# A change to a kernel

A Trainium2 kernel in raw Bass. Each change is traced through the code before it is run; then its result is given, and at the end why.

## The inputs

From the reference program:

~~~python
kernel_name = 'mk_conv_seq_d2_conv_nchw96_r4_490bd8'
~~~

The reference program's inputs, by name, type and shape:

~~~text
x: float32 [4, 24, 64, 64]
L0_conv_rpb_table: float32 [225, 3]
L0_conv_qkv_w: float32 [72, 24]
L0_conv_qkv_b: float32 [72]
L0_conv_proj_w: float32 [24, 24]
L0_conv_proj_b: float32 [24]
L0_conv_norm1_g: float32 [24]
L0_conv_norm1_b: float32 [24]
L0_conv_norm2_g: float32 [24]
L0_conv_norm2_b: float32 [24]
L0_conv_pin_w: float32 [126, 24]
L0_conv_dw_w: float32 [126, 1, 3, 3]
L0_conv_pout_w: float32 [24, 63]
L1_conv_w1: float32 [24, 24]
L1_conv_b1: float32 [24]
L1_conv_g1: float32 [24]
L1_conv_be1: float32 [24]
L1_conv_m1: float32 [24]
L1_conv_v1: float32 [24]
L1_conv_wg: float32 [48, 48]
L1_conv_bg: float32 [48]
L1_conv_gg: float32 [48]
L1_conv_beg: float32 [48]
L1_conv_mg: float32 [48]
L1_conv_vg: float32 [48]
L1_conv_w2: float32 [24, 48]
L1_conv_b2: float32 [24]
L1_conv_g2: float32 [24]
L1_conv_be2: float32 [24]
L1_conv_m2: float32 [24]
L1_conv_v2: float32 [24]
L1_conv_wf1: float32 [96, 24]
L1_conv_bf1: float32 [96]
L1_conv_wf2: float32 [24, 96]
L1_conv_bf2: float32 [24]
~~~

## The kernel

This version passes the check below. Parts that the changes do not touch are left out, as marked.

~~~python
from contextlib import ExitStack
import concourse.bass as bass
from concourse import mybir
F32 = mybir.dt.float32
F32R = mybir.dt.float32r
ALU = mybir.AluOpType
ACT = mybir.ActivationFunctionType
AX = mybir.AxisListType
B, C, H, W = 4, 24, 64, 64
NT = H * W
WS, SHIFT = 8, 4
NH, HD = 3, 8
HID = 63
BC = B * C
G2 = 2 * C
F4 = 4 * C
CH = 512
NCH = NT // CH
WT = WS * WS
NREG = 4
# ... lines 21 to 26 stand in the diff
PACK = {
    "eye": (128, 128), "wq": (KX, 128), "wk": (KX, 128), "wv": (KX, BC), "scales": (128, 4),
# ... lines 29 to 35 stand in the diff
PACK_AT, _at = {}, 0
for _name, (_r, _c) in PACK.items():
    PACK_AT[_name] = _at
    _at += _c
# ... lines 40 to 50 stand in the diff
        def sem(name):
            return ctx.enter_context(nc.semaphore(name))
        psum = ctx.enter_context(nc.psum_tensor("psum", [128, 8 * 512], F32))
        def bank(n, cols=512):
            return psum[:, 512 * n:512 * n + cols]
        pk = sb(ctx, "pk", [128, PACK_W])
        x1 = sb(ctx, "x1", [BC, H, W])
        small = sb(ctx, "small", [128, 16])
        wca = sb(ctx, "wca", [C * TA, 128])
        wcb = sb(ctx, "wcb", [C * TB, 128])
        sta = sb(ctx, "sta", [C * TA, 2, NT])
        stb = sb(ctx, "stb", [C * TB, 2, NT])
        def wt(name, c0=0, c1=None):
            r, c = PACK[name]
            a = PACK_AT[name]
            return pk[0:r, a + c0:a + (c if c1 is None else c1)]
        def vec(n):
            return wt("vecs", n, n + 1)
        stacked = [sta[0:BC, 0, :], stb[0:BC, 0, :]]
        att = ExitStack()
        xin = sb(att, "xin", [KX, NT])
        xtok = sb(att, "xtok", [128, NCH, GR * C])
        biasr = sb(att, "biasr", [128, 2, 2, NH * WT], F32R)
        posr = sb(att, "posr", [128, 128], F32R)
        cen = sb(att, "cen", [128, 2, GR, C])
        cen2 = sb(att, "cen2", [128, 2, GR, C])
        sqr = sb(att, "sqr", [128, 2, GR, C])
        sums = sb(att, "sums", [128, 2, GR])
        squares = sb(att, "squares", [128, 2, GR])
        var = sb(att, "var", [128, 2, GR])
        rstd = sb(att, "rstd", [128, 2, GR])
# ... lines 82 to 88 stand in the diff
        val = sb(att, "val", [128, 2, WS // 2, 2, 3, VW])
        diff = sb(att, "diff", [128, 2, 2, 2 * NH * WT])
        mx = sb(att, "mx", [128, 2, 2 * NH])
        pt = sb(att, "pt", [128, 2, 768])
        rz = sb(att, "rz", [128, 2, 12, 2])
        ot = sb(att, "ot", [128, 2, 2, 12, 16])
        mt = sb(att, "mt", [BC + 1, CH])
        x1s = sb(att, "x1s", [BC, 2, 8, W])
        att.close()
        late = ExitStack()
        gated = sb(late, "gated", [128, 2, NT])
        gel = sb(late, "gel", [64, 4, CH])
        x2 = sb(late, "x2", [BC, NT])
        hmin = sb(late, "hmin", [BC, 2, W])
        hpart = sb(late, "hpart", [BC, 2, 2, W])
        wmin = sb(late, "wmin", [BC, H, 2])
        near = sb(late, "near", [BC, 2, 8, W])
# ... lines 106 to 111 left out
        first_x_in, x_in, channels_in, rows_in = (sem(n) for n in ("first_x_in", "x_in", "channels_in", "rows_in"))
        first_in, bias_in, weights_in = sem("first_in"), sem("bias_in"), sem("weights_in")
        zeroed = sem("zeroed")
        bias_high, bias_ready = sem("bias_high"), sem("bias_ready")
        roots_ready, folding, folded = sem("roots_ready"), sem("folding"), sem("folded")
        shift_made, shift_ready = sem("shift_made"), sem("shift_ready")
        sum_ready, cen_ready, sqr_ready, ssq_ready, var_ready, rstd_ready, xhat_ready, xs_turned, xs_ready = (
            sem(n) for n in ("sum_ready", "cen_ready", "sqr_ready", "ssq_ready", "var_ready", "rstd_ready",
                             "xhat_ready", "xs_turned", "xs_ready"))
        rows_ready = sem("rows_ready")
# ... lines 122 to 127 stand in the diff
        q_made, k_made, stq_ready, kmv_ready = (sem(n) for n in ("q_made", "k_made", "stq_ready", "kmv_ready"))
        v0_made, v1_made, val_ready = sem("v0_made"), sem("v1_made"), sem("val_ready")
        scores_made, max_ready, diff_ready, turned, probs_ready, mixed = (
# ... lines 131 to 137 stand in the diff
        hpart_ready, hmin_ready = sem("hpart_ready"), sem("hmin_ready")
        near_ready, xj_ready, wg_made, gg_ready = (
            sem(n) for n in ("near_ready", "xj_ready", "wg_made", "gg_ready"))
        w2_made, x3_ready, wf1_made, gf_ready, wf2_made, yo_ready = (
            sem(n) for n in ("w2_made", "x3_ready", "wf1_made", "gf_ready", "wf2_made", "yo_ready"))
# ... lines 143 to 149 stand in the diff
            if isinstance(count, int) and count <= 0:
                return
# ... lines 152 to 171 stand in the diff
            tokens = xtok[:, :, :].rearrange("p m n -> p (m n)")
            two = 2 * GR * C
            p0, p1, p2, p3 = PACK_LOADS
            sp.dma_start(tokens[:, 0:two], xt[:, 0:two]).then_inc(first_x_in, 16)
            sp.dma_start(pk[:, p0:p1], pack[:, p0:p1]).then_inc(first_in, 16)
            sp.dma_start(xin[BC:KX, :], feat).then_inc(rows_in, 16)
            sp.dma_start(pk[:, p1:p2], pack[:, p1:p2]).then_inc(bias_in, 16)
# ... lines 179 to 216 stand in the diff
                for p in range(2):
                    own, other = slice(G2 * p, G2 * p + G2), slice(G2 * (1 - p), G2 * (1 - p) + G2)
                    sp.dma_start(chunk(stacked[p], c)[other], xj[own, c % 2, :]).then_inc(xj_in[c % 2], 16)
            place_xj(1)
            for c in range(NCH):
                if c + 2 < NCH:
                    place_xj(c + 2)
                sp.wait_ge(yo_ready, c + 1)
                sp.dma_start(out_rows[:, c * CH:(c + 1) * CH], yo[:, c % 2, :]).then_inc(stored[c % 2], 16)
            for par in range(2):
                sp.wait_ge(stored[par], 16 * NCH // 2)
        @block.gpsimd
# ... lines 229 to 236 stand in the diff
            for x in range(2):
                l = g.memset(blocks[64 * x:64 * x + 64, :, 2 * 2 * HD + x:2 * 2 * HD + x + 1], 1.0)
            l.then_inc(zeroed, 1)
            pool.wait_ge(zeroed, 2)
# ... lines 241 to 258 stand in the diff
                if isinstance(m, int) and m == 0:
                    g.tensor_copy(x1[:, H - SHIFT:H, :], x1s[:, par, 0:SHIFT])
                    g.tensor_copy(x1[:, 0:8 - SHIFT, :], x1s[:, par, SHIFT:8]).then_inc(x1_ready, 1)
                else:
# ... lines 263 to 272 stand in the diff
                if first:
                    root(0, m + 3, var_ready, rstd_ready)
                if second:
                    second_norm(i - 1, par)
                if before:
                    keep_x1(m - 1, 1 - par)
            step(0, 0, before=False, second=False)
            step(0, 1, second=False)
            with pool.Fori(1, 3) as i:
                step(i, 0)
                step(i, 1)
# ... lines 284 to 291 stand in the diff
                if isinstance(c, int) and c == 2:
                    pool.wait_ge(wg_made, 2)
                else:
                    wait(pool, xj_in[par], 32 * (i - 1 + par))
                g.tensor_tensor(xj[:, par, :], chunk(stacked[0], c), near[:, par].rearrange("p r w -> p (r w)"),
                                ALU.subtract).then_inc(xj_ready, 1)
            sub_near(0, 1)
            sub_near(1, 0)
# ... lines 300 to 304 left out
        def _(pe):
            mm = nc.tensor.matmul
            def make_qk(m, par):
# ... lines 308 to 310 left out
                mm(bank(6), wt("wq"), xs[:, par, :], start=True, stop=True).then_inc(q_made, 1)
                mm(bank(7), wt("wk"), xs[:, par, :], start=True, stop=True).then_inc(k_made, 1)
            def make_v(m, par):
                for odd, (free, made) in enumerate(((stq_ready, v0_made), (kmv_ready, v1_made))):
                    pe.wait_ge(free, m + 1)
                    for w in range(WS // 2):
                        t0 = (2 * w + odd) * WT
                        l = mm(bank(6 + odd)[0:WT, BC * w:BC * w + BC], xs[:, par, t0:t0 + WT], wt("wv"),
                               start=True, stop=True)
                    l.then_inc(made, 1)
            def turn_xhat(m):
                pe.wait_ge(xhat_ready, m + 1)
                for k in range(TOK):
                    l = nc.tensor.transpose(bank(7)[0:BC, 128 * k:128 * k + 128], xhat[:, k, :], wt("eye"))
# ... lines 325 to 333 stand in the diff
                n = WS * m + w
                if w == 0:
                    pe.wait_ge(stq_ready, m + 1)
                    pe.wait_ge(kmv_ready, m + 1)
                wait(pe, diff_ready, n - 1)
                s = bank(w % 2, 2 * NH * WT)
                mm(s, posr[:, :], biasr[:, w % 2].rearrange("k p n -> k (p n)"), start=True, stop=True)
                for p in range(2):
# ... lines 342 to 345 left out
            def turn(t, w0):
                pe.wait_ge(diff_ready, 2 * (t + 1))
                wait(pe, probs_ready, t)
                for p in range(2):
                    for k in range(3):
                        at = 384 * p + 128 * k
                        l = nc.tensor.transpose(psum[:, 1024 + at:1024 + at + 128],
                                                diff[:, (w0 // 2) % 2, p, 128 * k:128 * k + 128], wt("eye"))
                l.then_inc(turned, 1)
            def mix(m, l, par):
# ... lines 356 to 361 left out
                o = bank(4 + l // 2)
                for p in range(2):
                    for k in range(3):
                        at, src = VW * (6 * (l % 2) + 3 * p + k), 384 * p + 128 * k
                        x = mm(o[:, at:at + VW], pt[:, l % 2, src:src + 128], val[:, par, l, p, k, :],
                               start=True, stop=True)
                x.then_inc(mixed, 1)
            def turn_out(m, par):
                pe.wait_ge(ot_ready, 2 * m + 2)
                flat = ot[:, par].rearrange("k a n c -> k (a n c)")
                for k in range(4):
                    l = nc.tensor.transpose(bank(6)[0:BC, 128 * k:128 * k + 128], flat[:, BC * k:BC * k + BC],
                                            wt("eye"))
                l.then_inc(out_turned, 1)
            def project(m):
                pe.wait_ge(mt_ready, m + 1)
                src = mt[:, :].rearrange("k (t j q) -> k j t q", j=2, q=WT)
                dst = bank(6)[0:BC].rearrange("k (t e q) -> k e t q", e=2, q=WT)
                for e in range(2):
                    for j in range(2):
                        at = BC * (2 * e + j)
                        l = mm(dst[:, e], wt("wproj", at, at + BC), src[:, j], start=(j == 0), stop=(j == 1))
# ... lines 384 to 441 left out
            pe.wait_ge(folded, 1)
            pe.wait_ge(cen2_ready, 8)
            def gated_out(n):
                pe.wait_ge(gated_ready, (B - 1) * NCH + n + 1)
                wait(pe, x2_ready, n - 1)
                for p in range(2):
                    l = mm(bank(4 + n % 2)[0:BC], wt("pout", BC * p, BC * p + BC), chunk(gated[:, p, :], n),
                           start=(p == 0), stop=(p == 1))
                l.then_inc(pout_made, 1)
            def first_product(n):
                pe.wait_ge(x2_ready, n + 1)
                wait(pe, h_doubled, n - 1)
                mm(bank(6 + n % 2)[0:BC], wt("w1"), chunk(x2, n), start=True, stop=True).then_inc(w1_made, 1)
            for b in range(B):
                pe.wait_ge(edged, b + 1)
                for c in range(NCH):
                    u = NCH * b + c
                    wait(pe, gated_ready, u - 3)
                    mm(bank(u % 4), wca[:, :], chunk(sta[:, b % 2], c), start=True, stop=False)
                    mm(bank(u % 4), wcb[:, :], chunk(stb[:, b % 2], c), start=False, stop=True)\
                        .then_inc(conv_made, 1)
                    if b == B - 1 and c >= 1:
                        gated_out(c - 1)
                    if b == B - 1 and c >= 2:
                        first_product(c - 2)
            gated_out(NCH - 1)
            first_product(NCH - 2)
            first_product(NCH - 1)
            def grapher_in_first():
                for p in range(2):
                    mm(bank(p)[0:BC], wt("wgh", BC * p, BC * p + BC), chunk(stacked[0], 0), start=True, stop=False)
                pe.wait_ge(xj_ready, 1)
                for p in range(2):
                    mm(bank(p)[0:BC], wt("wgx", BC * p, BC * p + BC), xj[:, 0, :], start=False, stop=True)\
                        .then_inc(wg_made, 1)
            def grapher_in(i, par):
                pe.wait_ge(xj_in[par], 32 * (i + par))
                wait(pe, gg_ready, 2 * (2 * i + par))
                for p in range(2):
                    mm(bank(p)[0:BC], wt("wg", BC * p, BC * p + BC), chunk(stacked[p], 2 * i + par),
                       start=True, stop=True).then_inc(wg_made, 1)
            def grapher_out(c, par):
                wait(pe, x3_ready, c)
                for p in range(2):
                    pe.wait_ge(gg_ready, 2 * c + p + 1)
                    l = mm(bank(2)[0:BC], wt("w2", BC * p, BC * p + BC), gg[:, par, p, :],
                           start=(p == 0), stop=(p == 1))
                l.then_inc(w2_made, 1)
            def mlp_in(c, par):
                pe.wait_ge(x3_ready, c + 1)
                wait(pe, gf_ready, 3 * c)
                for f in range(3):
                    mm(bank(3 + f), wt("wf1", 128 * f, 128 * f + 128), x3[:, par, :], start=True, stop=True)\
                        .then_inc(wf1_made, 1)
            def mlp_out(c, par):
                wait(pe, yo_ready, c)
                for f in range(3):
                    pe.wait_ge(gf_ready, 3 * c + f + 1)
                    l = mm(bank(6)[0:BC], wt("wf2", BC * f, BC * f + BC), gf[:, par, f, :],
                           start=(f == 0), stop=(f == 2))
                l.then_inc(wf2_made, 1)
            for f in range(3):
                l = mm(bank(3)[:, f:f + 1], wt("wf1", 128 * f, 128 * f + 128), col(T2), start=True, stop=True)
            l.then_inc(shift_made, 1)
            grapher_in_first()
            pe.wait_ge(h_doubled, NCH)
# ... lines 508 to 523 left out
        def _(act):
            a = nc.scalar.activation
            def square(k, m, par, centred, done):
# ... lines 527 to 529 left out
                a(sqr[:, k], (cen2 if k else cen)[:, par], ACT.Square).then_inc(done, 1)
            def take_xs(m, par):
                act.wait_ge(xs_turned, m + 1)
                wait(act, v1_made, m - 1)
                a(xs[0:BC, par, :], bank(7)[0:BC], ACT.Identity, bias=vec(V_N1B), scale=vec(V_N1G))\
                    .then_inc(xs_ready, 1)
            def take_qk(m, par):
                act.wait_ge(q_made, m + 1)
                wait(act, scores_made, WS * (m - 1))
                for b in range(B):
                    rows = slice(32 * b, 32 * b + 32)
                    l = a(stq[rows, par, b // 2, :, 64 * (b % 2):64 * (b % 2) + 64],
                          bank(6)[rows].rearrange("p (w t) -> p w t", t=WT), ACT.Copy,
                          scale=wt("scales", 3, 4)[rows])
                l.then_inc(stq_ready, 1)
                act.wait_ge(k_made, m + 1)
                for i in range(NH):
                    base = kmv[:, par, 0, i, :]
                    dst = bass.AP(base.tensor, base.offset, [
                        base.ap[0], [2 * NH * WT, WS // 2], [NH * WT + (NH - 1 - 2 * i) * WT, 2], [1, WT]])
                    l = a(dst, bank(7).rearrange("p (w e t) -> p w e t", e=2, t=WT), ACT.Copy,
                          scale=wt("scales", i, i + 1))
                l.then_inc(kmv_ready, 1)
            def take_v(m, par):
# ... lines 554 to 556 left out
                for k, halves in enumerate(PLACES):
                    for x, (odd, i) in enumerate(halves):
                        v = bank(6 + odd)[0:WT, 0:4 * BC].rearrange("k (x j c) -> k x j c", j=2, c=C)
                        dst = val[64 * x:64 * x + 64, par, :, :, k, 0:4 * HD]\
                            .rearrange("k t p (j c) -> k (t p) j c", j=2)[:, :, :, HD * x:HD * x + HD]
                        l = a(dst, v[:, :, :, HD * i:HD * i + HD], ACT.Copy)
                l.then_inc(val_ready, 1)
            def take_out(m):
                act.wait_ge(out_turned, m + 1)
                wait(act, projected, m)
                a(mt[0:BC, :], bank(6)[0:BC], ACT.Copy).then_inc(mt_ready, 1)
# ... lines 568 to 571 left out
            def attend(m, par, coming=True, after=True, before=True, second=True):
                for l in range(4):
# ... lines 574 to 582 left out
                    if l == 2 and before:
                        take_out(m - 1)
# ... lines 585 to 592 left out
            a(col(R1), vec(V_V1), ACT.Sqrt, bias=vec(V_BNEPS))
            a(col(R2), vec(V_V2), ACT.Sqrt, bias=vec(V_BNEPS))
            a(col(RG), wt("vecs_g", 4, 5), ACT.Sqrt, bias=vec(V_BNEPS)).then_inc(roots_ready, 1)
            take_xs(0, 0)
            act.wait_ge(zeroed, 2)
            take_qk(0, 0)
            take_v(0, 0)
            take_xs(1, 1)
            exps(0, 0)
            attend(0, 0, before=False, second=False)
            attend(1, 1, second=False)
            with act.Fori(1, 3) as i:
                attend(2 * i, 0)
# ... lines 606 to 617 stand in the diff
                    a(chunk(x, n), bank(6 + n % 2)[0:BC], ACT.Identity, bias=col(T1), scale=col(S1)).then_inc(done, 1)
            act.wait_ge(folded, 1)
            for u in range(B * NCH):
                act.wait_ge(conv_made, u + 1)
                wait(act, gated_ready, u - 3)
                a(gel[:, u % 4, :], bank(u % 4)[0:64], ACT.Gelu).then_inc(gelu_ready, 1)
                c = u - (B - 1) * NCH
                if c >= 2:
                    normed(c - 2)
            normed(NCH - 2)
            normed(NCH - 1)
            def gelu_g(c, par):
                wait(act, w2_made, c - 1)
                for p in range(2):
                    act.wait_ge(wg_made, 2 * c + p + 1)
                    a(gg[:, par, p, :], bank(p)[0:BC], ACT.Gelu, bias=col(TG), scale=col(SG)).then_inc(gg_ready, 1)
            def gelu_f(c, par):
                wait(act, wf2_made, c - 1)
                for f in range(3):
                    act.wait_ge(wf1_made, 3 * c + f + 1)
                    a(gf[:, par, f, :], bank(3 + f), ACT.Gelu, bias=small[:, BF + f:BF + f + 1]).then_inc(gf_ready, 1)
# ... lines 639 to 651 left out
        def _(dve):
            v = nc.vector
            def centre(k, m, par):
                if k == 0:
                    src = (xtok[:, m, :] if isinstance(m, int) else xtok[:, bass.ds(m, 1), :].rearrange(
# ... lines 657 to 659 left out
                    summed, done, dst = sum_ready, cen_ready, cen[:, par]
                else:
                    src = bank(7)[:, 0:TOK * BC].rearrange("p (g c) -> p g c", c=C)
                    dve.wait_ge(x1_turned, m + 1)
                    if isinstance(m, int) and m >= 5:
                        dve.wait_ge(y_ready, m - 1)
                    summed, done, dst = sum2_ready, cen2_ready, cen2[:, par]
                v.tensor_reduce(sums[:, k, :], src, AX.X, ALU.add).then_inc(summed, 1)
                dve.wait_ge(summed, m + 1)
                v.scalar_tensor_tensor(dst, sums[:, k, :].unsqueeze(2).to_broadcast([128, GR, C]), -1.0 / C, src,
                                       ALU.mult, ALU.add).then_inc(done, 1)
            def variance(k, m):
                squared_, summed, done = ((sqr_ready, ssq_ready, var_ready), (sqr2_ready, ssq2_ready, var2_ready))[k]
                dve.wait_ge(squared_, m + 1)
                v.tensor_reduce(squares[:, k, :], sqr[:, k], AX.X, ALU.add).then_inc(summed, 1)
                dve.wait_ge(summed, m + 1)
                v.tensor_scalar(var[:, k, :], squares[:, k, :], 1.0 / C, LN_EPS, ALU.mult, ALU.add).then_inc(done, 1)
            def normalise(k, m, par):
                deviation = rstd[:, k, :].unsqueeze(2).to_broadcast([128, GR, C])
                if k == 0:
                    dve.wait_ge(rstd_ready, m + 1)
                    wait(dve, xs_turned, m)
                    v.tensor_tensor(xhat[:, :, :].rearrange("p k (b c) -> p (k b) c", c=C), cen[:, par],
                                    deviation, ALU.mult).then_inc(xhat_ready, 1)
                else:
                    dve.wait_ge(rstd2_ready, m + 1)
                    dve.wait_ge(gained_ready, m + 1)
                    v.tensor_tensor(cen2[:, par], gained[:, :, :], deviation, ALU.mult).then_inc(norm2_ready, 1)
            def subtract_max(m, w0):
                def by_head(w):
                    return bank(w % 2, 2 * NH * WT).rearrange("p (g k) -> p g k", k=WT)
# ... lines 691 to 694 left out
                for w in (w0, w0 + 1):
                    dve.wait_ge(max_ready, WS * m + w + 1)
                    dst = diff[:, (w0 // 2) % 2, :, NH * WT * (w % 2):NH * WT * (w % 2 + 1)]
                    v.tensor_tensor(dst.rearrange("p i (h k) -> p i h k", k=WT),
                                    by_head(w).rearrange("p (i h) k -> p i h k", i=2),
                                    mx[:, w % 2, :].rearrange("p (i h) -> p i h", i=2).unsqueeze(3)
                                    .to_broadcast([128, 2, NH, WT]), ALU.subtract).then_inc(diff_ready, 1)
            def divide(m, half, par):
                g = 2 * m + half
                dve.wait_ge(mixed, 2 * g + 2)
                o = bank(4 + half, 12 * VW).rearrange("p (n c) -> p n c", c=VW)
                v.reciprocal(rz[:, half], o[:, :, 4 * HD:4 * HD + 2]).then_inc(rz_ready, 1)
                dve.wait_ge(rz_ready, g + 1)
                wait(dve, out_turned, m - 1)
                for j in range(2):
                    rows = slice(64 * j, 64 * j + 64)
                    l = v.tensor_tensor(ot[rows, par, half].rearrange("p n (x d) -> p n x d", d=HD),
                                        o[rows, :, 2 * HD * j:2 * HD * j + 2 * HD]
                                        .rearrange("p n (x d) -> p n x d", d=HD),
                                        rz[rows, half].unsqueeze(3).to_broadcast([64, 12, 2, HD]), ALU.mult)
                l.then_inc(ot_ready, 1)
            def residual(m, par):
                dve.wait_ge(projected, m + 1)
                if isinstance(m, int) and m >= 5:
                    dve.wait_ge(x1_ready, m - 1)
                src = bank(6)[0:BC].rearrange("p (w r s) -> p w r s", r=WS, s=WS)
                add = chunk(xin[0:BC], m).rearrange("p (w r s) -> p w r s", r=WS, s=WS)
                dst = x1s[:, par]
                cut = WS - SHIFT
                v.tensor_tensor(dst[:, :, SHIFT:W - cut].rearrange("p r (w s) -> p w r s", s=WS),
                                src[:, 0:WS - 1], add[:, 0:WS - 1], ALU.add)
                v.tensor_tensor(dst[:, :, W - cut:W], src[:, WS - 1, :, 0:cut], add[:, WS - 1, :, 0:cut], ALU.add)
                v.tensor_tensor(dst[:, :, 0:SHIFT], src[:, WS - 1, :, cut:], add[:, WS - 1, :, cut:], ALU.add)\
# ... lines 728 to 731 left out
            def attend(m, par, coming=True, after=True, before=True, second=True):
# ... lines 733 to 746 left out
                if coming:
                    normalise(0, m + 2, par)
# ... lines 749 to 757 left out
                if second:
                    normalise(1, m - 2, par)
# ... lines 760 to 768 left out
            v.tensor_copy(posr[:, :], wt("posi"))
            places = [(odd, p, WT * i, WT * (NH - 1 - i if odd else i))
                      for odd in range(2) for i in range(NH) for p in range(2)]
            for odd, p, src, at in places:
                l = v.tensor_copy(biasr[0:WT, odd, p, at:at + WT], wt("rpb", src, src + WT))
            l.then_inc(bias_high, 1)
            normalise(0, 0, 0)
            variance(0, 1)
            dve.wait_ge(bias_high, 1)
            for odd, p, src, at in places:
                l = v.tensor_tensor(biasr[64:128, odd, p, at:at + WT], wt("rpb", src, src + WT),
                                    biasr[0:WT, odd, p, at:at + WT].bitcast(F32), ALU.subtract)
            l.then_inc(bias_ready, 1)
            normalise(0, 1, 1)
# ... lines 783 to 789 left out
            v.reciprocal(small[0:BC, R1:RG + 1], small[0:BC, R1:RG + 1]).then_inc(folding, 1)
            dve.wait_ge(folding, 1)
            norms = ((S1, R1, vec(V_G1), vec(V_B1), vec(V_M1), vec(V_BE1), T1),
                     (S2, R2, vec(V_G2), vec(V_B2), vec(V_M2), vec(V_BE2), T2),
                     (SG, RG, wt("vecs_g", 1, 2), wt("vecs_g", 0, 1), wt("vecs_g", 3, 4), wt("vecs_g", 2, 3), TG))
            for s, r, gain, b0, mean, beta, t in norms:
                v.tensor_tensor(col(s), col(r), gain, ALU.mult)
                l = v.tensor_tensor(col(t), b0, mean, ALU.subtract)
            l.then_inc(folding, 1)
# ... lines 799 to 806 stand in the diff
                attend(2 * i + 1, 1)
            attend(6, 0, coming=False)
            attend(7, 1, coming=False, after=False)
            centre(1, 6, 0)
            variance(1, 6)
            residual(7, 1)
# ... lines 813 to 822 stand in the diff
                        l = v.tensor_scalar(image[:, :, w:w + 1], image[:, :, w:w + 1],
                                            wt("edge", 2 * n + side, 2 * n + side + 1)[0:rows], None, ALU.mult)
                l.then_inc(edged, 1)
            def row_minima(n):
                v.tensor_reduce(wmin[:, 8 * n:8 * n + 8, :],
                                chunk(stacked[0], n).rearrange("p (r x q) -> p r q x", q=2, x=W // 2), AX.X, ALU.min)
            def parity_minima(n):
                dve.wait_ge(h_ready, n + 1)
                here = chunk(stacked[0], n)
                part = hmin if n == 0 else hpart[:, n % 2]
                v.tensor_reduce(part[:, :, :], here.rearrange("p (r q w) -> p q w r", q=2, w=W), AX.X, ALU.min)\
                    .then_inc(hpart_ready, 1)
                if n < NCH - 3:
# ... lines 836 to 840 left out
            def nearest(c, par):
                wait(dve, xj_ready, c - 1)
                for q in range(2):
                    wm = wmin[:, bass.ts(c, 8), :].rearrange("p (r q) x -> p q r x", q=2)[:, q]
                    v.tensor_tensor(near[:, par].rearrange("p (r q) (w x) -> p q r w x", q=2, x=2)[:, q],
                                    hmin[:, q, :].rearrange("p (w x) -> p w x", x=2).unsqueeze(1)
                                    .to_broadcast([BC, 4, W // 2, 2]),
                                    wm.unsqueeze(2).to_broadcast([BC, 4, W // 2, 2]), ALU.min)\
# ... lines 849 to 854 stand in the diff
            edges(0)
            for b in range(B):
                for c in range(NCH):
                    u = NCH * b + c
                    if c == NCH // 2 and b + 1 < B:
                        edges(b + 1)
                    dve.wait_ge(gelu_ready, u + 1)
                    v.tensor_tensor(gated[64 * (b % 2):64 * (b % 2) + 64, b // 2, c * CH:(c + 1) * CH],
                                    bank(u % 4)[64:128], gel[:, u % 4, :], ALU.mult).then_inc(gated_ready, 1)
                    if b == B - 1 and c >= 1:
                        second_residual(c - 1)
                    if b == B - 1 and c >= 3:
                        parity_minima(c - 3)
            second_residual(NCH - 1)
            parity_minima(NCH - 3)
            parity_minima(NCH - 2)
            parity_minima(NCH - 1)
# ... lines 872 to 876 left out
            for n in range(NCH - 3, NCH):
                row_minima(n)
            dve.wait_ge(shift_made, 1)
            v.tensor_tensor(small[:, BF:BF + 3], bank(3)[:, 0:3], wt("bf1"), ALU.add).then_inc(shift_ready, 1)
            def add_shortcut(c, par):
                dve.wait_ge(w2_made, c + 1)
                wait(dve, wf1_made, c - 1)
                v.scalar_tensor_tensor(x3[:, par, :], bank(2)[0:BC], col(S2), chunk(x2, c), ALU.mult, ALU.add)\
                    .then_inc(x3_ready, 1)
            def finish(i, par):
                dve.wait_ge(wf2_made, 2 * i + par + 1)
                wait(dve, stored[par], 16 * i)
                v.tensor_scalar(yo[:, par, :], bank(6)[0:BC], vec(V_BF2), None, ALU.add).then_inc(yo_ready, 1)
# ... lines 890 to 902 left out
    return nc
def lay_out(a):
    import numpy as np
    f = np.float32
    img, half = np.arange(B), np.arange(2)
    def blocks(w, rows=None, cols=None):
        o, n = w.shape
        m = np.zeros((B * n, B * o), f)
# ... lines 911 to 916 stand in the diff
    last_col = np.arange(W) >= W - SHIFT
    region = (2 * np.roll(last_row, WS)[:, None] + last_col[None, :]).reshape(H // WS, WS, W // WS, WS)
    region = region.transpose(0, 2, 1, 3).reshape(NT)
    feat = np.zeros((1 + NREG, NT), f)
    feat[0] = 1.0
    for r in range(NREG):
        feat[1 + r] = region == r
    qkv_w, qkv_b = a["L0_conv_qkv_w"], a["L0_conv_qkv_b"]
    p = {n: np.zeros(shape, f) for n, shape in PACK.items()}
    for b in range(B):
        rows = slice(C * b, C * b + C)
        p["wq"][rows, 32 * b:32 * b + C] = qkv_w[0:C].T
        p["wk"][rows, 32 * b:32 * b + C] = qkv_w[C:2 * C].T
        p["wv"][rows, rows] = qkv_w[2 * C:].T
        p["wq"][BC, 32 * b:32 * b + C] = qkv_b[0:C]
        p["wk"][BC, 32 * b:32 * b + C] = qkv_b[C:2 * C]
        p["wv"][BC, rows] = qkv_b[2 * C:]
# ... lines 934 to 942 left out
        for y, (odd, i) in enumerate(place for halves in PLACES for place in halves):
            at, to = 2 * C * pair + HD * y, BC * (2 * odd + j) + C * b
            p["wproj"][at:at + HD, to:to + C] = a["L0_conv_proj_w"][:, HD * i:HD * i + HD].T
        for odd in range(2):
            p["wproj"][BC, 2 * BC * odd + C * b:2 * BC * odd + C * b + C] = a["L0_conv_proj_b"]
        p["pout"][64 * j:64 * j + HID, BC * pair + C * b:BC * pair + C * b + C] = a["L0_conv_pout_w"].T
        cols = slice(BC * pair + G2 * j, BC * pair + G2 * j + G2)
        p["wgh"][rows, cols] = a["L1_conv_wg"][:, 0:C].T
        p["wgx"][rows, cols] = a["L1_conv_wg"][:, C:].T
        other = slice(G2 * (1 - pair) + C * j, G2 * (1 - pair) + C * j + C)
        p["wg"][rows, cols] = a["L1_conv_wg"][:, 0:C].T
        p["wg"][other, cols] = a["L1_conv_wg"][:, C:].T
        p["w2"][G2 * j:G2 * j + G2, BC * pair + C * b:BC * pair + C * b + C] = a["L1_conv_w2"].T
        p["wf1"][rows, F4 * b:F4 * b + F4] = a["L1_conv_wf1"].T
    y, z = np.divmod(np.arange(WT), WS)
    at = (y[:, None] - y[None, :] + WS - 1) * (2 * WS - 1) + z[:, None] - z[None, :] + WS - 1
    p["rpb"][:] = a["L0_conv_rpb_table"][at].transpose(0, 2, 1).reshape(WT, NH * WT)
# ... lines 960 to 963 left out
                   "L1_conv_be2", "L1_conv_m2", "L1_conv_v2", "L1_conv_bf2"]
    for n, name in enumerate(per_channel):
        p["vecs"][:, n] = np.tile(a[name], B)
    p["gain2"][:], p["shift2"][:] = a["L0_conv_norm2_g"], a["L0_conv_norm2_b"]
    p["vecs"][:, V_BNEPS] = BN_EPS
    for n, name in enumerate(["bg", "gg", "beg", "mg", "vg"]):
        p["vecs_g"][:, n] = np.tile(a["L1_conv_" + name], 2)
    p["bf1"][:] = np.tile(a["L1_conv_bf1"], B).reshape(3, 128).T
# ... lines 972 to 988 stand in the diff
    tokens = x.reshape(BC, NT // 128, 128).transpose(2, 1, 0).reshape(128, -1)
    return {"xw": np.ascontiguousarray(x), "xt": np.ascontiguousarray(tokens), "feat": feat, "pack": pack}
def kernel(**inputs):
    import numpy as np
    import concourse.bacc as bacc
    from concourse.bass_utils import run_bass_kernel_spmd
    arrays = lay_out({name: np.asarray(value) for name, value in inputs.items()})
    nc = bacc.Bacc("TRN2", target_bir_lowering=False, num_devices=1)
    args = [nc.dram_tensor(n, v.shape, F32, kind="ExternalInput").ap() for n, v in arrays.items()]
    out = nc.dram_tensor("out", (B, C, H, W), F32, kind="ExternalOutput").ap()
    build(nc, *args, out)
    return run_bass_kernel_spmd(nc, [arrays], core_ids=[0]).results[0]["out"]
~~~

## The check

Each version is built for the chip and then run in the instruction-level simulator with its race detector on. The run must end, and the outputs must be finite and agree with the reference within bounds. A version can fail by a data race, a semaphore race, a deadlock, NaN or inf, wrong values, a read of memory that it has not written, or a refusal by the build. The simulator fills memory that was never written with NaN and refuses most reads of bytes that still belong to an earlier tile. The race detector takes semaphore waits and drains, with what follows from them, as order. Queue order serves between TensorE's matmuls and transposes, except in the row-tile case below; on another engine it does not order a compute instruction's write after an earlier compute instruction's read, whatever the distance. It also counts as data races, when nothing orders them, two engines on one PSUM bank and 32-partition quadrant, reads included; two matmuls from different row tiles of one tiling mode into one bank and quadrant; and two Pool instructions in which different Q7 cores both read or both write the same 16 partitions, the cores being counted from each operand's start partition. A wait on an engine's compute instruction covers its earlier compute instructions. Most reads of SBUF or PSUM bytes last written under another tensor's name are refused, padding included.

## Change 1, to the kernel above

~~~diff
--- before.py
+++ after.py
@@ -21,6 +21,7 @@
 KX = BC + 1 + NREG
 TOK = CH // 128
 GR = TOK * B
+TAP_RUNS = (((0, 0, 3), (3, 3, 2)), ((0, 6, 3), (3, 5, 1)))
 TA, TB = 5, 4
 MASKED = -100.0
 LN_EPS, BN_EPS = 1e-5, 1e-5
@@ -29,7 +30,7 @@
     "vecs": (BC, 15), "vecs_g": (BC, 5),
     "rpb": (WT, NH * WT), "posi": (128, 128),
     "wproj": (BC + 1, 4 * BC), "gain2": (128, C), "shift2": (128, C), "edge": (C * TA, 4),
-    "bf1": (128, 3), "pin": (C * TA, 128), "dwa": (C * TA, 128), "dwb": (C * TB, 128),
+    "bf1": (128, 3), "pina": (C * TA, 128), "pinb": (C * TB, 128), "dwa": (C * TA, 128), "dwb": (C * TB, 128),
     "pout": (128, 2 * BC), "w1": (BC, BC), "wg": (BC, 2 * BC), "wgh": (BC, 2 * BC), "wgx": (BC, 2 * BC),
     "w2": (BC, 2 * BC), "wf1": (BC, B * F4), "wf2": (128, 3 * BC),
 }
@@ -40,11 +41,12 @@
 PACK_W = _at
 PACK_LOADS = (0, PACK_AT["rpb"], PACK_AT["wproj"], PACK_W)
 (V_N1G, V_N1B, V_B1, V_G1, V_BE1, V_M1, V_V1, V_B2, V_G2, V_BE2, V_M2, V_V2, V_BF2, V_BNEPS) = range(14)
+PAD = 128
 EARLY = (H - SHIFT - 2 * WS) * W * C // NT
 PLACES = (((0, 0), (0, 1)), ((0, 2), (1, 2)), ((1, 1), (1, 0)))
 VW = 2 * 2 * HD + 2
 def build(nc, xw, xt, feat, pack, out):
-    scratch = nc.dram_tensor("scratch", [B, C * NT], F32, kind="Internal").ap()
+    scratch = nc.dram_tensor("scratch", [B, PAD + C * NT + PAD], F32, kind="Internal").ap()
     with ExitStack() as ctx:
         def sb(stack, name, shape, dt=F32):
             return stack.enter_context(nc.sbuf_tensor(name, shape, dt))
@@ -82,7 +84,7 @@
         power = sb(att, "power", [128, GR])
         xhat = sb(att, "xhat", [128, TOK, BC])
         gained = sb(att, "gained", [128, GR, C])
-        ytok = sb(att, "ytok", [128, 2, GR, C])
+        ytok = sb(att, "ytok", [128, 2, B, TOK * C])
         xs = sb(att, "xs", [KX, 2, CH])
         stq = sb(att, "stq", [128, 2, 2, WS, 128])
         kmv = sb(att, "kmv", [128, 2, WS, NH, WT])
@@ -122,6 +124,8 @@
         x1_turned, sum2_ready, cen2_ready, sqr2_ready, ssq2_ready, var2_ready, rstd2_ready = (
             sem(n) for n in ("x1_turned", "sum2_ready", "cen2_ready", "sqr2_ready", "ssq2_ready", "var2_ready",
                              "rstd2_ready"))
+        last_root, last_rstd, last_norm, last_y = (
+            sem(n) for n in ("last_root", "last_rstd", "last_norm", "last_y"))
         gained_ready, norm2_ready, y_ready = sem("gained_ready"), sem("norm2_ready"), sem("y_ready")
         wrap_stored = sem("wrap_stored")
         y_stored = [sem(f"y_stored{par}") for par in range(2)]
@@ -131,7 +135,8 @@
             sem(n) for n in ("scores_made", "max_ready", "diff_ready", "turned", "probs_ready", "mixed"))
         rz_ready, ot_ready, out_turned, mt_ready, projected, x1s_ready, x1_ready = (
             sem(n) for n in ("rz_ready", "ot_ready", "out_turned", "mt_ready", "projected", "x1s_ready", "x1_ready"))
-        borders, stack_in, edged = sem("borders"), [sem(f"stack_in{j}") for j in range(2)], sem("edged")
+        bordered = sem("bordered")
+        pads_in, stack_in, edged = sem("pads_in"), [sem(f"stack_in{j}") for j in range(2)], sem("edged")
         conv_made, gelu_ready, gated_ready = sem("conv_made"), sem("gelu_ready"), sem("gated_ready")
         pout_made, x2_ready, w1_made, h_ready = sem("pout_made"), sem("x2_ready"), sem("w1_made"), sem("h_ready")
         h_doubled = sem("h_doubled")
@@ -143,7 +148,7 @@
         xj_in = [sem(f"xj_in{par}") for par in range(2)]
         stored = [sem(f"stored{par}") for par in range(2)]
         S1, T1, S2, T2, SG, TG, BF = 0, 1, 2, 3, 4, 5, 6
-        R1, R2, RG = 9, 10, 11
+        R1, R2, RG, ROOT = 9, 10, 11, 12
         def col(n, rows=BC):
             return small[0:rows, n:n + 1]
         def wait(eng, s, count):
@@ -152,20 +157,21 @@
             eng.wait_ge(s, count)
         def chunk(buf, n):
             return buf[:, bass.ts(n, CH)]
-        def tap_range(t):
-            off = (t // 3 - 1) * W + t % 3 - 1
-            return max(0, -off), max(0, off), NT - abs(off)
+        def shift_of(par):
+            shift = wt("shift2").unsqueeze(1).unsqueeze(1).to_broadcast([128, TOK, B, C])
+            return (ytok[:, par].rearrange("p b (k c) -> p k b c", c=C),
+                    cen2[:, par].rearrange("p (k b) c -> p k b c", b=B), shift)
+        RUNS = tuple((stack, k, t, n) for stack, runs in zip((sta, stb), TAP_RUNS) for k, t, n in runs)
         def y_count(m):
-            return 16 * B * (m // 2 + 2)
-        def load_copies(queue, b, taps, c0, c1):
-            src = scratch[b].rearrange("(c n) -> c n", c=C)
-            for t in taps:
-                stack, k = (sta, t) if t < TA else (stb, t - TA)
-                d0, s0, n = tap_range(t)
-                queue.dma_start(stack[C * k + c0:C * k + c1, b % 2, d0:d0 + n], src[c0:c1, s0:s0 + n])\
-                    .then_inc(stack_in[b % 2], 16)
+            return 16 * (m // 2 + 2)
+        def load_copies(queue, b, runs, c0, c1):
+            for stack, k, t, n in runs:
+                src = scratch[b]
+                off = PAD + (t // 3 - 1) * W + t % 3 - 1 + c0 * NT
+                src = bass.AP(src.tensor, src.offset + off, [[NT, c1 - c0], [1, n], [1, NT]])
+                queue.dma_start(stack[C * k + n * c0:C * k + n * c1, b % 2, :], src).then_inc(stack_in[b % 2], 16)
         def stack_count(b):
-            return 16 * (TA + TB) * (b // 2 + 1 + (b % 2 == 0))
+            return 16 * len(RUNS) * (b // 2 + 1 + (b % 2 == 0))
         block = ctx.enter_context(nc.Block())
         @block.sync
         def _(sp):
@@ -179,38 +185,43 @@
             sp.dma_start(tokens[:, two:], xt[:, two:]).then_inc(x_in, 16)
             sp.dma_start(pk[:, p2:p3], pack[:, p2:p3]).then_inc(weights_in, 16)
             sp.dma_start(xin[0:BC, :], xw).then_inc(channels_in, 16)
+            sp.dma_start(bass.AP(scratch.tensor, 0, [[2 * PAD + C * NT, B], [PAD + C * NT, 2], [1, PAD]]),
+                         feat[0:1, 0:2 * B * PAD].rearrange("o (b e n) -> (o b) e n", b=B, e=2))\
+                .then_inc(pads_in, 16)
             def store_y(m, par):
-                sp.wait_ge(y_ready, m + 1)
+                if isinstance(m, int) and m == NCH - 1:
+                    sp.wait_ge(last_y, 1)
+                else:
+                    sp.wait_ge(y_ready, m + 1)
                 at = (8 * m - SHIFT) * W
-                parts = [(0, TOK, at, y_stored[par])]
+                parts = [(slice(0, 128), at, y_stored[par])]
                 if isinstance(m, int) and m == 0:
-                    parts = [(0, TOK // 2, NT + at, wrap_stored), (TOK // 2, TOK // 2, 0, y_stored[par])]
-                for k0, k, token, done in parts:
+                    parts = [(slice(0, 64), NT + at, wrap_stored), (slice(64, 128), 0, y_stored[par])]
+                for own, token, done in parts:
                     if done is not wrap_stored and len(parts) > 1:
-                        sp.wait_ge(wrap_stored, 16 * B)
-                    for b in range(B):
-                        dst = scratch[b].rearrange("(t c) -> t c", c=C)[bass.ds(token, 128 * k), :]
-                        sp.dma_start(dst.rearrange("(k p) c -> p k c", p=128),
-                                     ytok[:, par].rearrange("p (k b) c -> p k b c", b=B)[:, k0:k0 + k, b, :])\
-                            .then_inc(done, 16)
+                        sp.wait_ge(wrap_stored, 16)
+                    count = TOK * (own.stop - own.start)
+                    dst = scratch[:, PAD:PAD + C * NT].rearrange("b (t c) -> b t c", c=C)[:, bass.ds(token, count), :]
+                    sp.dma_start(dst.rearrange("b (p k) c -> p b (k c)", k=TOK), ytok[own, par])\
+                        .then_inc(done, 16)
             store_y(0, 0)
             store_y(1, 1)
             with sp.Fori(1, 3) as i:
                 store_y(2 * i, 0)
                 store_y(2 * i + 1, 1)
-            sp.wait_ge(borders, 1)
+            sp.wait_ge(pads_in, 16)
             for m in (4, 5):
                 sp.wait_ge(y_stored[m % 2], y_count(m))
-            load_copies(sp, 0, range(TA + TB), 0, EARLY)
+            load_copies(sp, 0, RUNS, 0, EARLY)
             store_y(6, 0)
             store_y(7, 1)
             for m in (6, 7):
                 sp.wait_ge(y_stored[m % 2], y_count(m))
-            load_copies(sp, 0, range(TA), EARLY, C)
+            load_copies(sp, 0, RUNS[:2], EARLY, C)
             for b in range(1, B):
                 if b >= 2:
                     sp.wait_ge(conv_made, NCH * (b - 1))
-                load_copies(sp, b, range(TA + TB), 0, C)
+                load_copies(sp, b, RUNS, 0, C)
             out_rows = out.rearrange("b c h w -> (b c) (h w)")
             def place_xj(c):
                 sp.wait_ge(xj_ready, c + 1)
@@ -229,8 +240,8 @@
         def _(pool):
             g = nc.gpsimd
             g.memset(stq[:], 0.0)
-            g.memset(power[:], -0.5).then_inc(y_stored[0], 16 * B)
-            g.memset(mt[:], 1.0).then_inc(y_stored[1], 16 * B)
+            g.memset(power[:], -0.5).then_inc(y_stored[0], 16)
+            g.memset(mt[:], 1.0).then_inc(y_stored[1], 16)
             g.memset(val[:], 0.0).then_inc(zeroed, 1)
             pool.wait_ge(zeroed, 1)
             blocks = val[:, :, :, :, :, :].rearrange("k a t p n c -> k (a t p n) c")
@@ -241,18 +252,18 @@
             def root(k, n, varied, done):
                 pool.wait_ge(varied, n)
                 g.tensor_tensor(rstd[:, k, :], var[:, k, :], power[:, :], ALU.pow).then_inc(done, 1)
-            def second_norm(i, par):
-                m = 2 * i + par
+            def with_gain(m, par):
                 pool.wait_ge(cen2_ready, m + 1)
                 g.tensor_tensor(gained[:, :, :], cen2[:, par],
                                 wt("gain2").unsqueeze(1).to_broadcast([128, GR, C]), ALU.mult)\
                     .then_inc(gained_ready, 1)
+            def second_norm(i, par):
+                m = 2 * i + par
+                with_gain(m, par)
                 root(1, m + 1, var2_ready, rstd2_ready)
                 pool.wait_ge(norm2_ready, m + 1)
-                pool.wait_ge(y_stored[par], 16 * B * (i + 1))
-                g.tensor_tensor(ytok[:, par], cen2[:, par],
-                                wt("shift2").unsqueeze(1).to_broadcast([128, GR, C]), ALU.add)\
-                    .then_inc(y_ready, 1)
+                pool.wait_ge(y_stored[par], 16 * (i + 1))
+                g.tensor_tensor(*shift_of(par), ALU.add).then_inc(y_ready, 1)
             def keep_x1(m, par):
                 pool.wait_ge(x1s_ready, m + 1)
                 r0 = 8 * m - SHIFT
@@ -263,10 +274,6 @@
                     g.tensor_copy(x1[:, bass.ds(r0, 8), :], x1s[:, par]).then_inc(x1_ready, 1)
             root(0, 1, var_ready, rstd_ready)
             root(0, 2, var_ready, rstd_ready)
-            for stack in (sta, stb):
-                g.memset(stack[:, :, 0:W + 1], 0.0)
-                l = g.memset(stack[:, :, NT - W - 1:NT], 0.0)
-            l.then_inc(borders, 1)
             pool.wait_ge(weights_in, 16)
             def step(i, par, first=True, before=True, second=True):
                 m = 2 * i + par
@@ -284,8 +291,8 @@
             step(3, 0, first=False)
             step(3, 1, first=False)
             second_norm(3, 0)
+            with_gain(7, 1)
             keep_x1(7, 1)
-            second_norm(3, 1)
             def sub_near(i, par):
                 c = 2 * i + par
                 pool.wait_ge(near_ready, 2 * (c + 1))
@@ -325,9 +332,9 @@
                 l.then_inc(xs_turned, 1)
             def turn_x1(m, par):
                 pe.wait_ge(x1s_ready, m + 1)
-                rows = x1s[:, par].rearrange("k r w -> k (r w)")
+                rows = x1s[:, par].rearrange("b r w -> b (r w)").rearrange("b (p k) -> b k p", k=TOK)
                 for k in range(TOK):
-                    l = nc.tensor.transpose(bank(7)[:, BC * k:BC * k + BC], rows[:, 128 * k:128 * k + 128],
+                    l = nc.tensor.transpose(bank(7)[:, BC * k:BC * k + BC], rows[:, k, :],
                                             wt("eye", 0, BC)[0:BC])
                 l.then_inc(x1_turned, 1)
             def scores(m, w, par):
@@ -606,12 +613,16 @@
                 attend(2 * i + 1, 1)
             attend(6, 0, coming=False)
             attend(7, 1, coming=False, after=False)
+            take_out(7)
             square(1, 6, 0, cen2_ready, sqr2_ready)
-            take_out(7)
+            a(small[0:BC, ROOT:ROOT + 1], vec(V_BNEPS), ACT.Sqrt)
             square(1, 7, 1, cen2_ready, sqr2_ready)
+            act.wait_ge(var2_ready, NCH)
+            act.wait_ge(rstd2_ready, NCH - 1)
+            a(rstd[:, 1, :], var[:, 1, :], ACT.Sqrt).then_inc(last_root, 1)
             for m in (6, 7):
                 act.wait_ge(y_stored[m % 2], y_count(m))
-            load_copies(act, 0, range(TA, TA + TB), EARLY, C)
+            load_copies(act, 0, RUNS[2:], EARLY, C)
             def normed(n):
                 act.wait_ge(w1_made, n + 1)
                 for x, done in zip(stacked, (h_ready, h_doubled)):
@@ -799,8 +810,8 @@
             dve.wait_ge(folding, 2)
             for s, r, gain, b0, mean, beta, t in norms:
                 l = v.scalar_tensor_tensor(col(t), col(t), col(s), beta, ALU.mult, ALU.add)
-            v.tensor_tensor(wca[:, :], wt("pin"), wt("dwa"), ALU.mult)
-            v.tensor_tensor(wcb[:, :], wt("pin")[0:C * TB], wt("dwb"), ALU.mult).then_inc(folded, 1)
+            v.tensor_tensor(wca[:, :], wt("pina"), wt("dwa"), ALU.mult)
+            v.tensor_tensor(wcb[:, :], wt("pinb"), wt("dwb"), ALU.mult).then_inc(folded, 1)
             attend(1, 1, second=False)
             with dve.Fori(1, 3) as i:
                 attend(2 * i, 0)
@@ -813,10 +824,21 @@
             normalise(1, 6, 0)
             centre(1, 7, 1)
             variance(1, 7)
-            normalise(1, 7, 1)
+            dve.wait_ge(last_root, 1)
+            v.reciprocal(rstd[:, 1, :], rstd[:, 1, :]).then_inc(last_rstd, 1)
+            dve.wait_ge(last_rstd, 1)
+            dve.wait_ge(gained_ready, NCH)
+            v.tensor_tensor(cen2[:, 1], gained[:, :, :], rstd[:, 1, :].unsqueeze(2).to_broadcast([128, GR, C]),
+                            ALU.mult).then_inc(last_norm, 1)
+            dve.wait_ge(last_norm, 1)
+            dve.wait_ge(y_stored[1], y_count(5))
+            v.tensor_tensor(*shift_of(1), ALU.add).then_inc(last_y, 1)
             def edges(b):
                 j = b % 2
                 dve.wait_ge(stack_in[j], stack_count(b))
+                v.memset(sta[0:3 * C, j, 0:W], 0.0)
+                v.memset(stb[0:3 * C, j, NT - W:NT], 0.0).then_inc(bordered, 1)
+                dve.wait_ge(bordered, b + 1)
                 for n, (stack, rows) in enumerate(((sta, C * TA), (stb, C * TB))):
                     image = stack[:, j].rearrange("k (h w) -> k h w", w=W)
                     for side, w in enumerate((0, W - 1)):
@@ -849,6 +871,8 @@
                         .then_inc(near_ready, 1)
             def second_residual(n):
                 dve.wait_ge(pout_made, n + 1)
+                if n == 0:
+                    dve.wait_ge(x1_ready, NCH)
                 v.tensor_tensor(chunk(x2, n), bank(4 + n % 2)[0:BC],
                                 x1[:, 8 * n:8 * n + 8, :].rearrange("p r w -> p (r w)"), ALU.add)\
                     .then_inc(x2_ready, 1)
@@ -911,6 +935,9 @@
         for b in range(B):
             m[n * b:n * b + n, o * b:o * b + o] = w.T
         return m
+    def stack_rows(n):
+        return [(slice(C * k + j, C * (k + count), count), t + j)
+                for k, t, count in TAP_RUNS[n] for j in range(count)]
     x = np.roll(a["x"], (WS - SHIFT, -SHIFT), axis=(2, 3))
     x = x.reshape(BC, H // WS, WS, W // WS, WS).transpose(0, 1, 3, 2, 4).reshape(BC, NT)
     last_row = np.arange(H) >= H - SHIFT
@@ -972,17 +999,16 @@
     pin, taps = a["L0_conv_pin_w"], a["L0_conv_dw_w"].reshape(2 * HID, 9)
     for part in range(2):
         outs, src = slice(64 * part, 64 * part + HID), slice(HID * part, HID * part + HID)
-        for t in range(TA + TB):
-            name, k = ("dwa", t) if t < TA else ("dwb", t - TA)
-            if t < TA:
-                p["pin"][C * t:C * t + C, outs] = pin[src].T
-            p[name][C * k:C * k + C, outs] = taps[None, src, t]
+        for n, (weights, taps_of) in enumerate((("pina", "dwa"), ("pinb", "dwb"))):
+            for rows, t in stack_rows(n):
+                p[weights][rows, outs] = pin[src].T
+                p[taps_of][rows, outs] = taps[None, src, t]
     p["w1"][:] = blocks(a["L1_conv_w1"])
     p["wf2"][:] = blocks(a["L1_conv_wf2"]).reshape(3, 128, BC).transpose(1, 0, 2).reshape(128, 3 * BC)
-    for n, (first, count) in enumerate(((0, TA), (TA, TB))):
-        for k in range(count):
+    for n in range(2):
+        for rows, t in stack_rows(n):
             for side, reach in enumerate((0, 2)):
-                p["edge"][C * k:C * k + C, 2 * n + side] = (first + k) % 3 != reach
+                p["edge"][rows, 2 * n + side] = t % 3 != reach
     pack = np.zeros((128, PACK_W), f)
     for n, (r, c) in PACK.items():
         pack[0:r, PACK_AT[n]:PACK_AT[n] + c] = p[n]
~~~

### Trace

1. Hunks in order.
 - Adds `TAP_RUNS`, splits `pin` into `pina`/`pinb`, adds `PAD = 128`; `scratch` rows become PAD + C*NT + PAD.
 - `ytok` is reshaped to [128, 2, B, TOK*C].
 - New semaphores: `last_root`, `last_rstd`, `last_norm`, `last_y`, `bordered`, `pads_in`; `borders` goes; `small` gains column ROOT = 12.
 - `shift_of`, `RUNS`, `y_count`, `load_copies` and `stack_count` are rewritten.
 - SP: a pad DMA, one store per chunk, loads by run.
 - Pool: increments of 16, `with_gain` split out, border memsets removed, chunk 7's norm moved away.
 - PE: `turn_x1` takes tokens at stride 4.
 - ACT: `take_out(7)` moves ahead, a Sqrt warm-up, the last root.
 - DVE: last reciprocal, product and shift; border memsets; an `x1_ready` wait.
 - Host: weights, taps and edge masks follow `stack_rows`.

2. Token order. `rows[:, k, :]` under "b (p k) -> b k p" puts token 4p+k on partition p in bank 7 columns 96k. `shift_of` writes `ytok` as (b, k c), reading `cen2` as (k b). The store's "b (p k) c -> p b (k c)" merges strides 24 and 1, giving token 4p+k at 96p+24k. The two agree. For m=0, `at` = -256, so partitions 0:64 hold 256 tokens for 3840..4095, and 64:128 go to token 0. Shapes are [64, 4, 96] on both sides.

3. Counts on `y_stored`. Each starts at 16 from Pool. `y_stored[0]` gains 16 for m = 0, 2, 4, 6 (the wrap part is on `wrap_stored`), reaching 64 after m=4 and 80 after m=6. `y_count(4)` = 64 and `y_count(6)` = 80. `second_norm` waits for 16*(i+1): 16 at i=0, 32 at i=1 (store of m-2 landed), 64 at i=3. Could one wait be met by two stores in flight? Store m needs `y_ready`, whose producer waited for store m-2 in full, so one is in flight per semaphore. For m=7, DVE waits `y_stored[1]` >= `y_count(5)` = 64 first, which plays that part.

4. Counts on `stack_in`. Four runs. For b=0: 4 early + 2 on SP + 2 on ACT = 8, so 128; `stack_count(0)` = 64*2 = 128. b=2: 192. b=1: 64; b=3: 128. All match. b=2 is issued after `conv_made` >= 8 and b=3 after 16, so the slot has been read.

5. Do the loads read anything unwritten? Offset for tap 0, channel 0 is 128-65 = 63, inside the front pad; tap 8 of channel 23 ends 65 into the back pad. The pad DMA fills both ends of all four rows, from `feat[0]`, 1024 ones out of 4096. SP waits `pads_in` 16. ACT has no such wait, but its `y_stored[0]` >= 80 needs store 6, which SP issues after `sp.wait_ge(pads_in, 16)`. Ordered.

6. Early loads against later stores. EARLY = 44*64*24//4096 = 16. Chunks to m=5 cover 2816 tokens, 67584 elements per image. Channel 15 under tap 8 reaches 65536+65 = 65601. It is written, and store 6 starts at 67584, so no overlap.

7. Boundary values. Taps 0..2 are wrong in row 0, zeroed by `v.memset(sta[0:3 * C, j, 0:W], 0.0)`; taps 6..8 in the last row by the `stb` memset. Side columns, including the one-element spill of taps 3 and 5, fall to `edge`, which multiplies finite data. `stack_rows` gives row C*k + count*c + j tap t+j, the order of [[NT, c], [1, n], [1, NT]]. `pina`, `pinb`, `dwa`, `dwb` and `edge` use the same rows. `bordered` rises once per call, and the wait for b+1 covers the memset before it.

8. Is the 3-D source against a 2-D destination legal? Destination [n*(c1-c0), NT] steps partitions in dim 0 only; source [c, n, NT] has equal element count in equal order. The Trainium skill's DMA page, Rules for kernel authors, lets a source repeat elements and warns about SBUF partition steps in later dims, absent here. Whether the builder insists on equal ranks is not shown; this remains a risk, not a finding.

9. Chunk 7's root. ACT overwrites `rstd[:, 1, :]` after `var2_ready` 8 and `rstd2_ready` 7. Might DVE's `normalise(1, 6, 0)` still be reading? It precedes `variance(1, 7)` on DVE, whose completion ACT awaits, covering it. DVE's write of `var` for 7 follows Pool's root for 6 through `rstd2_ready` 7. Then `last_root` → reciprocal → `last_rstd` → product → `last_norm` → shift, each waited. `gained` for 7 is written after `norm2_ready` 7; DVE waits `gained_ready` 8, which also ends Pool's read of `cen2[:, 1]`. ACT's square read of it ended at `sqr2_ready` 8. Sqrt followed by reciprocal of var+eps equals the power -0.5 within tolerance; the ScalarE page recommends that combination of functions over Rsqrt.

10. Moved `take_out(7)`: it needs `out_turned` 8, hence `ot_ready` 16 from DVE's `attend(7)`, before `centre(1, 6, 0)`. DVE's `variance(1, 6)` then waits for square 6, behind `take_out(7)`; nothing that `take_out` needs comes after that variance. PE's tail order is left out, but `turn_x1(6)` needs `x1s_ready` 7, and `cen2_ready` 6 for bank 7. No cycle in the printed lines. The warm-up writes only column 12, which no printed line reads.

11. Removed Pool work. `y_ready` now ends at 7; the printed waits ask for at most 7 (store 6) or `m - 1` = 6 in `centre`. The old final Pool shift also covered `keep_x1(7, 1)`; now it runs unordered until `dve.wait_ge(x1_ready, NCH)` in `second_residual(0)`, ahead of the first read of `x1`. Its other access is `x1s`, an `att` buffer that a late buffer may alias. Running offsets put `x1s` near 105 KB in the region; `gated` ends at 32768, `gel` at 40960 and `x2` at 57344, so nothing written before that wait reaches it.

12. Other aliasing. `gel` lies over `cen2` and `sqr`, `x2` over `rstd`, `gained`, `ytok`. Their last readers precede `last_y` or the stores, and edges(0) comes after `stack_in` 128, which comes after both final stores. Ordered.

13. Space: `pk` grows by 128 columns to 3503, 14012 bytes. With `x1`, `small`, `wca`, `wcb`, `sta`, `stb` that makes about 97020; `att` is about 109232. The sum, 206252, is below about 212,800 with over 6 KB spare.

14. The DVE shift has three free dims with a broadcast, like `nearest`; all in SBUF starting at partition 0, so legal there and on Pool.

15. Weighing: no fault found. The riskiest new access is ACT's overwrite of `rstd[:, 1, :]`, closed by `act.wait_ge(var2_ready, NCH)`; the residual doubt is the builder's acceptance of the unequal-rank DMA. The forecast is a pass.

Verdict before the run: it passes the check (chance of passing: 77 in 100).

### Result

The version passed the check.

## Why change 1 passed

A near version failed with a data race:

~~~text
RaceCondition: Single-core race (core 0)
READ(x1) without proper synchronization with prior op WRITE(x1) which is Pool instruction #50, but this READ is only synchronized with Pool instructions through #49.
Prior Instruction I-294 :  PL TensorCopy wait:S[x1s_ready]>=8 out=[dt.float32@x1_set+3328:[[4096, 96], [1, 512]]] in=[dt.float32@x1s_set+512:[[1024, 96], [1, 512]]]  update:S[x1_ready]++1
Current Instruction I-2915 : DVE TensorTensor wait:S[pout_made]>=7 out=[dt.float32@x2_set+3072:[[4096, 96], [1, 512]]] in=[dt.float32@psum_set+2048:[[4096, 96], [1, 512]], dt.float32@x1_set+3072:[[4096, 96], [1, 512]]] op=AluOpType.add  update:S[x2_ready]++1
~~~

From that version to this one:

~~~diff
--- before.py
+++ after.py
@@ -872,4 +872,6 @@
             def second_residual(n):
                 dve.wait_ge(pout_made, n + 1)
+                if n == 0:
+                    dve.wait_ge(x1_ready, NCH)
                 v.tensor_tensor(chunk(x2, n), bank(4 + n % 2)[0:BC],
                                 x1[:, 8 * n:8 * n + 8, :].rearrange("p r w -> p (r w)"), ALU.add)\
~~~

The weakest place is Pool's last write to `x1`. Before the change, `second_norm(3, 1)` followed `keep_x1(7, 1)`, so its `y_ready` increment, through the store, the stack loads and `edges`, also covered that copy. Now Pool's work before `sub_near` ends with `with_gain(7, 1)` and `keep_x1(7, 1)`. DVE makes the last shift, and the store waits for `last_y`. `gained_ready` only covers Pool work before the copy.

The line that restores the order is `dve.wait_ge(x1_ready, NCH)` under `if n == 0:`. The eighth `x1_ready` increment is on the copy itself, and one wait serves every later DVE read.

The near version lacks only those two lines. Its message names the pair: Pool's copy writes `x1` from 8·7−4 = row 52, offset 3328, and the add for n = 6 reads 512 elements from 3072, so 3328 to 3583 are shared. It is synchronised through Pool #49, likely the `gained` product, while the copy is #50. The rule is the checker's: a wait on an engine's compute instruction covers its earlier compute instructions, not later ones.

The trace in hindsight. The forecast was right. Step 11 decided it: it saw that "The old final Pool shift also covered `keep_x1(7, 1)`" and closed this with the `x1_ready` wait, the very line the near version lacks. Recounts agree: `y_stored[0]` 64 and 80, `stack_in` 128, 64, 192, 128, pad offset 63, early reach 65601 below 67584, `pk` 3503 columns, total 206252 bytes. Step 15 put the `rstd` overwrite first; the near run shows the `x1` read as a demonstrated risk. Step 10 rested partly on PE's left-out tail order. The pass settles for the checker that tail, and the builder's acceptance of the unequal-rank DMA left open in step 8; neither is settled for the chip.

To carry over. When an engine's final instruction is moved to another engine, list the earlier writes on the old engine that its increment covered, and find a wait that covers each write, such as one on its own semaphore or on a later compute instruction of that engine, before the first reader.
